# Attention layer: reordered start-up and re-interleaved max-score, K, V and score work across the PE, ACT, DVE and SP streams

A Trainium2 kernel in raw Bass, reviewed for correctness before it was run.

## The reference

~~~python
import numpy as np
import jax
import jax.numpy as jnp
def _softmax(x, axis=-1):
    return jax.nn.softmax(x, axis=axis)
def _gelu(x):
    return jax.nn.gelu(x, approximate=True)
def _silu(x):
    return jax.nn.silu(x)
def _sigmoid(x):
    return jax.nn.sigmoid(x)
def _layernorm(x, axis=-1, eps=1e-5):
    m = jnp.mean(x, axis=axis, keepdims=True)
    v = jnp.var(x, axis=axis, keepdims=True)
    return (x - m) / jnp.sqrt(v + eps)
def _scatter_add(tgt, idx, src, axis=0):
    return tgt.at[idx].add(src)
def _segment_sum(src, seg, n):
    return jax.ops.segment_sum(src, seg, n)
kernel_name = 'mk_adj_resnorm_d2_adj_256_7b468e'
def setup_inputs(seed: int = 0):
    np.random.seed(seed)
    _w = jnp.asarray
    def _rec_inputs():
        import jax
        import jax.numpy as jnp
        _gk = jax.random.key(seed)
        x = -0.0002928 + 1 * jax.random.normal(jax.random.fold_in(_gk, 1), (16, 1024, 256), jnp.float32)
        _w = (1.0 + jnp.arange(1024, dtype=jnp.float32)) ** -0.5
        _w = _w / _w.mean()
        _pij = jnp.clip(0.0078125 * _w[:, None] * _w[None, :], 0.0, 1.0)
        _a = jax.random.uniform(jax.random.fold_in(_gk, 2), (1024, 1024)) < _pij
        _a = jnp.logical_or(_a, jnp.swapaxes(_a, -1, -2))
        _a = jnp.logical_or(_a, jnp.eye(1024, dtype=bool))
        _af = _a.astype(jnp.float32)
        _af = _af * jax.random.uniform(jax.random.fold_in(_gk, 3), (1024, 1024), jnp.float32, 0.05, 5.06092)
        adj = _af
        return x, adj
    x, adj = _rec_inputs()
    def _L0_gnn_setup():
        import jax, jax.numpy as jnp
        import numpy as np
        HEADS = 4
        key = jax.random.key(seed)
        k1, k2, k3 = jax.random.split(key, 3)
        B, N, C = (16, 1024, 256)
        x = jax.random.normal(k1, (B, N, C), dtype=jnp.float32)
        para = jnp.ones((1, C, 32, 32), dtype=jnp.float32)
        adj = jax.random.normal(k2, (N, N), dtype=jnp.float32)
        kv_w = jax.random.normal(k3, (C, 2 * C), dtype=jnp.float32) * 0.02
        return {'x': x, 'para': para, 'adj': adj, 'kv_w': kv_w}
    _L0_gnn_all = _L0_gnn_setup()
    _L0_gnn_in = {k: v for k, v in _L0_gnn_all.items() if k in ('para', 'kv_w', )}
    del _L0_gnn_all
    def _L1_gnn_setup():
        import jax, jax.numpy as jnp
        import numpy as np
        EPS = 1e-05
        def _batchnorm(x, gamma, beta):
            mu = jnp.mean(x, axis=0)
            var = jnp.var(x, axis=0)
            return (x - mu) * jax.lax.rsqrt(var + EPS) * gamma + beta
        key = jax.random.key(seed)
        ks = jax.random.split(key, 4)
        b, n, d, h, o = (32, 2048, 256, 512, 256)
        features = jax.random.normal(ks[0], (b, n, d), dtype=jnp.float32)
        A = jax.random.uniform(ks[1], (n, n), dtype=jnp.float32)
        lim1 = float(np.sqrt(6.0 / (d + h)))
        W1 = jax.random.uniform(ks[2], (h, d), minval=-lim1, maxval=lim1, dtype=jnp.float32)
        b1 = jnp.zeros((h,), jnp.float32)
        lim2 = float(np.sqrt(6.0 / (h + o)))
        W2 = jax.random.uniform(ks[3], (o, h), minval=-lim2, maxval=lim2, dtype=jnp.float32)
        b2 = jnp.zeros((o,), jnp.float32)
        g1 = jnp.ones((h,), jnp.float32)
        be1 = jnp.zeros((h,), jnp.float32)
        g2 = jnp.ones((o,), jnp.float32)
        be2 = jnp.zeros((o,), jnp.float32)
        return {'features': features, 'A': A, 'W1': W1, 'b1': b1, 'g1': g1, 'be1': be1, 'W2': W2, 'b2': b2, 'g2': g2, 'be2': be2}
    _L1_gnn_all = _L1_gnn_setup()
    _L1_gnn_in = {k: v for k, v in _L1_gnn_all.items() if k in ('W1', 'b1', 'g1', 'be1', 'W2', 'b2', 'g2', 'be2', )}
    del _L1_gnn_all
    return {
        "x": x,
        "adj": adj,
        "L0_gnn_para": _L0_gnn_in["para"],
        "L0_gnn_kv_w": _L0_gnn_in["kv_w"],
        "L1_gnn_W1": _L1_gnn_in["W1"],
        "L1_gnn_b1": _L1_gnn_in["b1"],
        "L1_gnn_g1": _L1_gnn_in["g1"],
        "L1_gnn_be1": _L1_gnn_in["be1"],
        "L1_gnn_W2": _L1_gnn_in["W2"],
        "L1_gnn_b2": _L1_gnn_in["b2"],
        "L1_gnn_g2": _L1_gnn_in["g2"],
        "L1_gnn_be2": _L1_gnn_in["be2"],
    }
def reference(x, adj, L0_gnn_para, L0_gnn_kv_w, L1_gnn_W1, L1_gnn_b1, L1_gnn_g1, L1_gnn_be1, L1_gnn_W2, L1_gnn_b2, L1_gnn_g2, L1_gnn_be2):
    import jax
    import jax.numpy as jnp
    def _L0_gnn_ref(x, para, adj, kv_w):
        import jax, jax.numpy as jnp
        import numpy as np
        HEADS = 4
        B, N, C = x.shape
        h = HEADS
        hd = C // h
        fea = jnp.transpose(x, (0, 2, 1))
        c_adj = jnp.mean(fea, axis=1)
        diff = c_adj[:, None, :] - c_adj[:, :, None]
        A = jnp.abs(jnp.abs(jax.nn.sigmoid(diff) - 0.5) - 0.5) * 2.0
        A_s = (A + jnp.transpose(A, (0, 2, 1))) * 0.5
        Wg = adj[None, :, :] * A_s
        g = jnp.einsum('bcn,bnm->bcm', fea, Wg)
        g = jax.nn.relu(g * para.reshape(1, C, N))
        q = jnp.transpose(g, (0, 2, 1)).reshape(B, N, h, hd).transpose(0, 2, 1, 3)
        kv = (x @ kv_w).reshape(B, N, 2, h, hd).transpose(2, 0, 3, 1, 4)
        k, v = (kv[0], kv[1])
        scale = (1.0 + 1e-06) / (np.sqrt(hd) + 1e-06)
        attn = jax.nn.softmax(jnp.einsum('bhnd,bhmd->bhnm', q, k) * scale, axis=-1)
        out = jnp.einsum('bhnm,bhmd->bhnd', attn, v)
        return out.transpose(0, 2, 1, 3).reshape(B, N, C)
    def _L1_gnn_ref(features, A, W1, b1, g1, be1, W2, b2, g2, be2):
        import jax, jax.numpy as jnp
        import numpy as np
        EPS = 1e-05
        def _batchnorm(x, gamma, beta):
            mu = jnp.mean(x, axis=0)
            var = jnp.var(x, axis=0)
            return (x - mu) * jax.lax.rsqrt(var + EPS) * gamma + beta
        b, n, d = features.shape
        A_norm = A + jnp.eye(n, dtype=A.dtype)
        deg = jnp.sum(A_norm, axis=0) + jnp.sum(A_norm, axis=1) - jnp.diagonal(A_norm)
        dinv = jax.lax.rsqrt(deg)
        A_hat = A_norm * dinv[:, None] * dinv[None, :]
        agg = jnp.einsum('nm,bmd->bnd', A_hat, features)
        x = agg.reshape(-1, d)
        h = jax.nn.relu(_batchnorm(x @ W1.T + b1, g1, be1))
        out = h @ W2.T + b2
        out = _batchnorm(out, g2, be2)
        return out.reshape(b, n, -1)
    x = _layernorm(x + _L0_gnn_ref(x, L0_gnn_para, adj, L0_gnn_kv_w), axis=-1)
    x = _layernorm(x + _L1_gnn_ref(x, adj, L1_gnn_W1, L1_gnn_b1, L1_gnn_g1, L1_gnn_be1, L1_gnn_W2, L1_gnn_b2, L1_gnn_g2, L1_gnn_be2), axis=-1)
    return x
_drawn_inputs = setup_inputs
def setup_inputs(seed=0):
    import zlib
    import numpy as np
    out = dict(_drawn_inputs(seed))
    spreads = {'L0_gnn_para': (1.0, 0.2),
     'L1_gnn_b1': (0.0, 0.1),
     'L1_gnn_g1': (1.0, 0.2),
     'L1_gnn_be1': (0.0, 0.1),
     'L1_gnn_b2': (0.0, 0.1),
     'L1_gnn_g2': (1.0, 0.2),
     'L1_gnn_be2': (0.0, 0.1)}
    factors = {}
    for name, (base, spread) in spreads.items():
        noise = np.random.default_rng([zlib.crc32(name.encode()), seed]).standard_normal(out[name].shape)
        drawn = base * np.exp(spread * noise) if base else spread * noise
        out[name] = jnp.asarray(drawn.astype(out[name].dtype))
    for name, factor in factors.items():
        out[name] = (out[name] * factor).astype(out[name].dtype)
    return out
~~~

## The kernel before

This version passed the check below.

Parts that the change does not touch are left out, as marked.

~~~python
import concourse.bass as bass
from concourse import mybir
from contextlib import ExitStack
import itertools
F32 = mybir.dt.float32
F32R = mybir.dt.float32r
ALU = mybir.AluOpType
ACT = mybir.ActivationFunctionType
AX = mybir.AxisListType
P = 128
BANK = 512
HEADS = 4
EPS = 1e-5
def wait(eng, sem, count):
    if isinstance(count, int) and count <= 0:
        return
    eng.wait_ge(sem, count)
def over_batches(eng, n, body):
    body(0, n == 1)
    if n > 2:
        with eng.Fori(1, n - 1) as b:
            body(b, False)
    if n > 1:
        body(n - 1, True)
def row_moments(nc, dve, stats, part, mean, veps, n, part_done, veps_done, base, sign=1.0):
    mean_a, mean_b, sq_a, sq_b = (stats[:, :, k] for k in (1, 4, 2, 5))
    nc.vector.tensor_tensor(part[:, 0, :], mean_a, mean_b, ALU.add).then_inc(part_done, 1)
    nc.vector.tensor_tensor(part[:, 1, :], mean_a, mean_b, ALU.subtract).then_inc(part_done, 1)
    nc.vector.tensor_tensor(part[:, 2, :], sq_a, sq_b, ALU.add).then_inc(part_done, 1)
    wait(dve, part_done, base + 3)
    nc.vector.tensor_scalar(mean, part[:, 0, :], 0.5 * sign, None, ALU.mult).then_inc(part_done, 1)
    nc.vector.tensor_tensor(part[:, 1, :], part[:, 1, :], part[:, 1, :], ALU.mult).then_inc(part_done, 1)
    wait(dve, part_done, base + 5)
    nc.vector.scalar_tensor_tensor(part[:, 2, :], part[:, 2, :], 4.0 / n, part[:, 1, :], ALU.mult, ALU.add)\
        .then_inc(part_done, 1)
    wait(dve, part_done, base + 6)
    nc.vector.tensor_scalar(veps, part[:, 2, :], 0.25, EPS, ALU.mult, ALU.add).then_inc(veps_done, 1)
def attention_layer(nc, x, adj, para, kv_w, sums, x1):
    B, N, C = x.shape
    T = N // P
    CT = C // P
    HD = C // HEADS
    NH = N // BANK
    SCALE = (1.0 + 1e-6) / (HD ** 0.5 + 1e-6)
    WR, DR, AR, PR = 3, 3, 2, 4
    PAIRS = T // 2
    MAX_FIRST = [0, 1, 1, 1]
    MAX_MID = [0, 1, 1, 0]
    MAX_LAST = [1, 1, 1, 0]
    SUM_PAIR, DEN_PAIR, BACK_PAIR = 1, 2, 3
    POOL_ADDS = T - 2
    x_v = x.rearrange("b (p t) c -> b p t c", t=T)
    res_v = x.rearrange("b (t p) c -> b p t c", p=P)
    x1_v = x1.rearrange("b (t p) c -> b p t c", p=P)
    adj_v = adj.rearrange("(p t) m -> t p m", t=T)
    sums_v = sums.rearrange("(p t) -> p t", t=T)
    sums_row = sums.rearrange("(o n) -> o n", o=1).broadcast_to([P, N])
    para_v = para.rearrange("o (c p) h w -> p (o c) (h w)", p=P)
    kvw_v = kv_w.rearrange("(c p) n -> p c n", p=P)
    with ExitStack() as ctx:
        def sb(name, shape, dt=F32):
            return ctx.enter_context(nc.sbuf_tensor(name, shape, dt))
        def pb(name, shape):
            return ctx.enter_context(nc.psum_tensor(name, shape, F32))
        def sem(name):
            return ctx.enter_context(nc.semaphore(name))
        ident = sb("ident", [P, P])
        neg_para = sb("neg_para", [P, CT, N])
        kvw_hi = sb("kvw_hi", [P, CT, 2 * C], F32R)
        kvw_lo = sb("kvw_lo", [P, CT, 2 * C], F32R)
        adj_ring = sb("adj_ring", [P, AR, N])
        scr = sb("scr", [P, DR, N])
# ... lines 73 to 76 left out
        x_lo = sb("x_lo", [P, T, C], F32R)
        xT_hi = sb("xT_hi", [P, CT, N], F32R)
        xT_lo = sb("xT_lo", [P, CT, N], F32R)
        cb = sb("cb", [P, N])
        csum = sb("csum", [P, T])
# ... lines 82 to 122 left out
        def _(sp):
# ... lines 124 to 126 left out
            def load_x(b):
                wait(sp, s["xt_ready"], 2 * b)
                wait(sp, s["x_split"], b)
                sp.dma_start(x32[:, :, :], x_v[b]).then_inc(s["x_in"], 16)
            def spread_sums(b):
                wait(sp, s["xhi_done"], T * (b + 1))
                sp.dma_start(sums_v, csum[:, :]).then_inc(s["sums_out"], 16)
# ... lines 134 to 136 left out
            def copy_kb(b, h):
                wait(sp, s["kh_done"], 4 * b + h + 1)
                if h > 1:
                    wait(sp, s["row_done"], 4 * b + h)
                elif h == 1:
                    wait(sp, s["qh_done"], 4 * b + 1)
                else:
                    wait(sp, s["row_done"], 4 * b)
                sp.dma_start(kb[h % 2][own(h), :].bitcast(F32), ka[h][own(h), :].bitcast(F32))\
                    .then_inc(kb_in[h % 2], 16)
# ... lines 147 to 149 left out
            def store_row(b, h):
                wait(sp, s["row_done"], 4 * b + h + 1)
                r = other(h).start
                sp.dma_start(qb[h][r:r + 1, :].rearrange("o (t p) -> o t p", p=P).bitcast(F32),
# ... lines 154 to 157 left out
            def body(b, last):
# ... lines 159 to 178 left out
                if not last:
                    spread_sums(b + 1)
                store_row(b, 2)
                copy_kb(b, 3)
                store_row(b, 3)
                if not last:
                    load_adj(b + 1, 2)
                    load_adj(b + 1, 3)
                    copy_kb(b + 1, 0)
            load_x(0)
            sp.dma_start(scr[:, 0, :].rearrange("p (c n) -> p c n", c=CT), kvw_v).then_inc(s["kvw_in"], 16)
            load_adj(0, 0)
            load_adj(0, 1)
            sp.dma_start(neg_para[:, :, :], para_v).then_inc(s["para_in"], 16)
            spread_sums(0)
            load_adj(0, 2)
            load_adj(0, 3)
            sp.wait_ge(s["kq_set"], 2 * HEADS)
            copy_kb(0, 0)
            over_batches(sp, B, body)
            store_x1(B - 1)
            wait(sp, s["x1_out"], 16 * B)
        @block.gpsimd
        def _(pool):
            pool.memset(ident[:, :], 0.0).then_inc(s["ident_set"], 1)
            pool.wait_ge(s["ident_set"], 1)
            pool.affine_select(out=ident[:, :], in_=ident[:, :], compare_op=ALU.not_equal, fill=1.0, base=0,
# ... lines 206 to 208 left out
            for k in range(2 + HEADS):
                if k:
                    pool.wait_ge(s["kq_set"], k)
                operand, h = (kb[k], k) if k < 2 else (qb[k - 2], k - 2)
                pool.memset(operand[other(h), :].bitcast(F32), 0.0).then_inc(s["kq_set"], 1)
            for h in range(2):
# ... lines 215 to 240 left out
        def _(act):
            def xt_high(b, half):
                wait(act, s["xt_ready"], 2 * b + half + 1)
                nc.scalar.activation(xT_hi[:, :, half * BANK:(half + 1) * BANK], mx_ps[:, :, :], ACT.Copy)\
                    .then_inc(s["xth_done"], 1)
            def distance(b, n):
                if n == 0:
                    wait(act, s["cb_in"], 16 * (b + 1))
# ... lines 249 to 251 left out
                nc.scalar.activation(scr[:, n % DR, :], cb[:, :], ACT.Abs, bias=csum[:, n:n + 1], scale=-1.0)\
                    .then_inc(s["abs_done"], 1)
            def tanh_half(b, n):
                wait(act, s["abs_done"], 8 * b + n + 1)
                d = scr[:, n % DR, :]
                nc.scalar.activation(d, d, ACT.Tanh, scale=0.5 / C).then_inc(s["tanh_done"], 1)
            def w_high(b, n):
                wait(act, s["w_done"], 8 * b + n + 1)
                wait(act, s["g_step"], 8 * b if n < WR else 8 * b + n - WR + 1)
                nc.scalar.activation(w_hi[:, n % WR, :], scr[:, n % DR, :], ACT.Copy).then_inc(s["whi_done"], 1)
            def k_high(b, h):
                wait(act, s["k_ready"], 2 * b + h // 2 + 1)
                src = (mx_ps, pv_ps)[h // 2]
                nc.scalar.activation(ka[h][own(h), :], src[own(h), :, :].rearrange("p a n -> p (a n)"), ACT.Copy)\
# ... lines 266 to 273 left out
            def exponential(b, h, i):
# ... lines 275 to 279 left out
                elif i == PR - 1:
                    wait(act, s["acc_done"], 4 * b + h)
                else:
                    wait(act, s["pool_added"], POOL_ADDS * (4 * b + h) + max(1, i - PR))
                nc.scalar.activation(probs[:, i % PR, :], sc_ps[:, t % 2, :], ACT.Exp, scale=SCALE)\
                    .then_inc(s["exp_done"], 1)
            def head_copy(b, h):
                wait(act, s["pv_done"], 32 * b + 8 * h + 8)
                wait(act, s["back_ready"], 4 * b + h - 1)
                wait(act, s["denT_ready"], 4 * b + h)
                nc.scalar.activation(heads_t[:, h % 2, :], pv_ps[:, h % 2, :], ACT.Copy).then_inc(s["copied_out"], 1)
            def den_copy(b, h):
                wait(act, s["sum_ready"], 4 * b + h + 1)
                wait(act, s["back_ready"], 4 * b + h)
                nc.scalar.activation(heads_t[:, (h + 1) % 2, :], pv_ps[:, h % 2, :], ACT.Copy)\
                    .then_inc(s["den_copied"], 1)
            def normalise(b):
# ... lines 297 to 300 left out
                last.then_inc(s["res_done"], 1)
            def x_high(b, tiles):
                wait(act, s["x_in"], 16 * (b + 1))
                wait(act, s["g_step"], 8 * b)
                wait(act, s["sums_out"], 16 * b)
                for n in tiles:
                    nc.scalar.activation(x_hi[:, n, :], x32[:, n, :], ACT.Copy, accum_out=csum[:, n:n + 1])\
                        .then_inc(s["xhi_done"], 1)
            def prepare(b, h, p):
                if h == 0 and p:
                    x_high(b, (range(0, 3), range(3, 6), range(6, 8))[p - 1])
                if h == 2 and p:
                    distance(b, p - 1)
                    tanh_half(b, p - 1)
                if (h, p) == (3, 0):
                    xt_high(b, 0)
                if (h, p) == (3, 1):
                    w_high(b, 0)
                    xt_high(b, 1)
                    w_high(b, 1)
                if (h, p) == (3, 2):
                    w_high(b, 2)
                    distance(b, 3)
                    tanh_half(b, 3)
                    k_high(b, 0)
                    k_high(b, 1)
            def body(b, last):
                before = not isinstance(b, int) or b > 0
                if before:
                    head_copy(b - 1, HEADS - 1)
                distance(b, 4)
                tanh_half(b, 4)
                w_high(b, 3)
                if before:
                    den_copy(b - 1, HEADS - 1)
                distance(b, 5)
                tanh_half(b, 5)
                w_high(b, 4)
                distance(b, 6)
                tanh_half(b, 6)
                w_high(b, 5)
                distance(b, 7)
                tanh_half(b, 7)
                w_high(b, 6)
                w_high(b, 7)
                q_high(b, 0)
                q_high(b, 1)
                v_copy(b, 0)
                k_high(b, 2)
                k_high(b, 3)
                q_high(b, 2)
                q_high(b, 3)
                if before:
                    normalise(b - 1)
                v_copy(b, 1)
                for h in range(HEADS):
                    for p in range(PAIRS):
                        exponential(b, h, 2 * p)
                        exponential(b, h, 2 * p + 1)
                        if not last:
                            prepare(b + 1, h, p)
                        if h and p == 0:
                            head_copy(b, h - 1)
                        if h and p == SUM_PAIR:
                            den_copy(b, h - 1)
            act.wait_ge(s["consts_set"], 3)
            for h in range(HEADS):
                for p in range(PAIRS):
                    prepare(0, h, p)
            over_batches(act, B, body)
            head_copy(B - 1, HEADS - 1)
            den_copy(B - 1, HEADS - 1)
            normalise(B - 1)
        @block.vector
        def _(dve):
            dve.memset(ones[:, :], 1.0).then_inc(s["consts_set"], 1)
            kvw32 = scr[:, 0, :].rearrange("p (c n) -> p c n", c=CT)
            dve.wait_ge(s["kvw_in"], 16)
            nc.vector.tensor_copy(kvw_hi[:, :, :], kvw32).then_inc(s["consts_set"], 1)
            dve.wait_ge(s["consts_set"], 2)
            nc.vector.tensor_tensor(kvw_lo[:, :, :], kvw32, kvw_hi[:, :, :].bitcast(F32), ALU.subtract)\
                .then_inc(s["consts_set"], 1)
            def split_x(b):
                wait(dve, s["xhi_done"], T * (b + 1))
                nc.vector.tensor_tensor(x_lo[:, :, :], x32[:, :, :], x_hi[:, :, :].bitcast(F32), ALU.subtract)\
                    .then_inc(s["x_split"], 1)
            def xt_low(b, half):
                wait(dve, s["xth_done"], 2 * b + half + 1)
                cols = slice(half * BANK, (half + 1) * BANK)
                nc.vector.tensor_tensor(xT_lo[:, :, cols], mx_ps[:, :, :], xT_hi[:, :, cols].bitcast(F32),
                                        ALU.subtract).then_inc(s["xtl_done"], 1)
            def weigh(b, n):
                wait(dve, s["tanh_done"], 8 * b + n + 1)
                wait(dve, adj_in[n % AR], 16 * (4 * b + n // AR + 1))
# ... lines 395 to 406 left out
            def q_times_para(b, c):
# ... lines 408 to 411 left out
                nc.vector.tensor_tensor(scr[:, c, :], sc_ps[:, c, :], neg_para[:, c, :], ALU.mult)\
                    .then_inc(s["qt_done"], 1)
            def q_low(b, h):
                wait(dve, s["qh_done"], 4 * b + h + 1)
                nc.vector.scalar_tensor_tensor(qb[h][own(h), :], scr[own(h), h // 2, :], 0.0,
                                               qa[h][own(h), :].bitcast(F32), ALU.max, ALU.subtract)\
                    .then_inc(s["ql_done"], 1)
            def maxima(b, h, tiles):
                for n in tiles:
                    count = 16 * (4 * b + h) + 2 * n
# ... lines 422 to 426 left out
                    for nh in range(NH):
                        wait(dve, s["mx_ready"], count + nh + 1)
                        nc.vector.tensor_reduce(mx2[:, nh, n:n + 1], mx_ps[:, nh, :], AX.X, ALU.max)\
                            .then_inc(s["max_done"], 1)
# ... lines 431 to 434 left out
            def maxima_row(b, h):
                wait(dve, s["rowT_ready"], 4 * b + h + 1)
                wait(dve, s["row_in"], 16 * (4 * b + h))
                src = (mx_ps if h else sc_ps)[0:T, 0, 0:P]
                nc.vector.tensor_scalar(row[:, :], src, -1.0, None, ALU.mult).then_inc(s["row_done"], 1)
            def add_last(b, h):
                wait(dve, s["exp_done"], 32 * b + 8 * h + 8)
# ... lines 442 to 464 left out
            def moments(b):
                wait(dve, s["stats_done"], T * (b + 1))
                row_moments(nc, dve, stats, part, neg_mean[:, :], veps[:, :], C, s["mv_done"], s["veps_done"], 6 * b,
                            sign=-1.0)
            def body(b, last):
                before = not isinstance(b, int) or b > 0
                if before:
                    add_last(b - 1, HEADS - 1)
                weigh(b, 4)
                w_low(b, 3)
                weigh(b, 5)
                w_low(b, 4)
                if before:
                    invert_sums(b - 1, HEADS - 1)
                weigh(b, 6)
                w_low(b, 5)
                if before:
                    add_head(b - 1, HEADS - 1)
                weigh(b, 7)
                w_low(b, 6)
                w_low(b, 7)
                if before:
                    row_stats(b - 1)
                if before:
                    moments(b - 1)
                q_times_para(b, 0)
                q_times_para(b, 1)
                maxima(b, 0, range(T))
                maxima_row(b, 0)
                q_low(b, 0)
                k_low(b, 2)
                k_low(b, 3)
                maxima(b, 1, range(0, 4))
                q_low(b, 1)
                maxima(b, 1, range(4, T))
                maxima_row(b, 1)
                for h in (1, 2):
                    q_low(b, h + 1)
                    maxima(b, h + 1, range(0, 1))
                    add_last(b, h - 1)
                    maxima(b, h + 1, range(1, 4))
                    if h == 1 and not last:
                        split_x(b + 1)
                    maxima(b, h + 1, range(4, 7))
                    invert_sums(b, h - 1)
                    maxima(b, h + 1, range(7, T))
                    maxima_row(b, h + 1)
                    add_head(b, h - 1)
                    if h == 2 and not last:
                        weigh(b + 1, 0)
                add_last(b, 2)
                if not last:
                    weigh(b + 1, 1)
                    xt_low(b + 1, 0)
                    w_low(b + 1, 0)
                    weigh(b + 1, 2)
                    xt_low(b + 1, 1)
                    w_low(b + 1, 1)
                invert_sums(b, 2)
                if not last:
                    w_low(b + 1, 2)
                    weigh(b + 1, 3)
                    k_low(b + 1, 0)
                    k_low(b + 1, 1)
                add_head(b, 2)
            split_x(0)
            for n in range(3):
                weigh(0, n)
            xt_low(0, 0)
            w_low(0, 0)
            xt_low(0, 1)
            w_low(0, 1)
            w_low(0, 2)
            weigh(0, 3)
            k_low(0, 0)
            k_low(0, 1)
            dve.wait_ge(s["para_in"], 16)
            nc.vector.tensor_scalar(neg_para[:, :, :], neg_para[:, :, :], -1.0, None, ALU.mult)\
                .then_inc(s["consts_set"], 1)
            dve.wait_ge(s["consts_set"], 4)
            over_batches(dve, B, body)
            add_last(B - 1, HEADS - 1)
            invert_sums(B - 1, HEADS - 1)
            add_head(B - 1, HEADS - 1)
            row_stats(B - 1)
            moments(B - 1)
        @block.tensor
        def _(pe):
            def product(out, terms):
                for k, (lhsT, rhs) in enumerate(terms):
                    ins = nc.tensor.matmul(out, lhsT, rhs, start=k == 0, stop=k == len(terms) - 1)
                return ins
            def split_terms(pairs):
                out = []
                for (a_hi, a_lo), (b_hi, b_lo) in pairs:
                    out += [(a_hi, b_hi), (a_lo, b_hi), (a_hi, b_lo)]
                return out
            def transpose_x(b, half):
                wait(pe, s["x_in"], 16 * (b + 1))
                wait(pe, s["xtl_done"], 2 * b + half)
                wait(pe, s["row_done"], 4 * b)
                for c in range(CT):
                    for q in range(4):
                        ins = nc.tensor.transpose(mx_ps[:, c, q * P:(q + 1) * P],
                                                  x32[:, 4 * half + q, c * P:(c + 1) * P], ident[:, :])
                ins.then_inc(s["xt_ready"], 1)
            def k_product(b, c, halves=range(NH)):
                if c == 0:
                    wait(pe, s["xtl_done"], 2 * b + 2)
                    wait(pe, s["row_done"], 4 * b)
                else:
                    wait(pe, s["res_added"], 4 * b)
                out = (mx_ps, pv_ps)[c]
                ws = slice(c * P, (c + 1) * P)
                for nh in halves:
                    cols = slice(nh * BANK, (nh + 1) * BANK)
                    ins = product(out[:, nh, :], split_terms(
                        [((kvw_hi[:, k, ws], kvw_lo[:, k, ws]), (xT_hi[:, k, cols], xT_lo[:, k, cols]))
                         for k in range(CT)]))
                if nh == NH - 1:
                    ins.then_inc(s["k_ready"], 1)
            def v_product(b, j, tiles=range(4)):
                if j == 0:
                    wait(pe, s["kl_done"], 4 * b + 2)
                else:
                    wait(pe, s["v_evac"], 2 * b + 1)
                for m in tiles:
                    rows = slice((4 * j + m) * P, (4 * j + m + 1) * P)
                    ins = product(mx_ps[:, m // 2, (m % 2) * C:(m % 2 + 1) * C], split_terms(
                        [((xT_hi[:, k, rows], xT_lo[:, k, rows]), (kvw_hi[:, k, C:2 * C], kvw_lo[:, k, C:2 * C]))
                         for k in range(CT)]))
                if m == 3:
                    ins.then_inc(s["v_ready"], 1)
            def g_product(b):
# ... lines 599 to 601 left out
                for n in range(T):
                    wait(pe, s["wlo_done"], 8 * b + n + 1)
                    for c in range(CT):
                        ch = slice(c * P, (c + 1) * P)
                        for nh in range(NH):
                            cols = slice(nh * BANK, (nh + 1) * BANK)
                            terms = split_terms([((x_hi[:, n, ch], x_lo[:, n, ch]),
                                                  (w_hi[:, n % WR, cols], w_lo[:, n % WR, cols]))])
                            for k, (lhsT, rhs) in enumerate(terms):
                                ins = nc.tensor.matmul(sc_ps[:, c, cols], lhsT, rhs,
                                                       start=n == 0 and k == 0, stop=n == T - 1 and k == 2)
                        if n == T - 1 and c == 0:
# ... lines 614 to 619 left out
                    if before and n == 3:
                        transpose_back(b - 1, HEADS - 1)
            def max_scores(b, h, n):
                if h == 0:
                    if n == 0:
# ... lines 625 to 630 left out
                elif n == 0:
                    wait(pe, s["row_done"], 4 * b + h)
                    wait(pe, qa_in[h], 16 * (b + 1))
                    wait(pe, s["kl_done"], 4 * b + h + 1)
                    if h == 1:
                        wait(pe, s["v_evac"], 2 * b + 2)
                for nh in range(NH):
                    if h and n:
                        wait(pe, s["max_done"], 16 * (4 * b + h) + 2 * (n - 1) + nh + 1)
                    out = mx_ps[:, nh, :] if h else sc_ps[:, n % 2, nh * BANK:(nh + 1) * BANK]
                    rows = slice(0, P) if h else own(h)
                    nc.tensor.matmul(out, qa[h][rows, n * P:(n + 1) * P], ka[h][rows, nh * BANK:(nh + 1) * BANK],
                                     start=True, stop=True).then_inc(s["mx_ready"], 1)
            def transpose_maxima(b, h):
# ... lines 645 to 648 left out
                out = (mx_ps if h else sc_ps)[0:T, 0, 0:P]
                nc.tensor.transpose(out, mxs[:, :], ident[:, :]).then_inc(s["rowT_ready"], 1)
            def scores(b, h, i, parts=(0, 1)):
                t = 8 * h + i
                if 0 in parts:
                    wait(pe, s["exp_done"], 32 * b + t - 1)
                    if t < 2:
                        wait(pe, s["qt_done"], 2 * b + t + 1)
                        wait(pe, s["row_done"], 4 * b + 1)
                    if i == 0:
                        wait(pe, qa_in[h], 16 * (b + 1))
# ... lines 660 to 673 left out
            def values(b, h, i):
# ... lines 675 to 679 left out
                elif i == 0:
                    wait(pe, s["res_added"], 4 * b + h - 1)
                for nh in range(NH):
                    ins = nc.tensor.matmul(pv_ps[nh * HD:(nh + 1) * HD, h % 2, :], v[:, i, h * HD:(h + 1) * HD],
                                           probs[:, i % PR, nh * BANK:(nh + 1) * BANK],
                                           start=i == 0, stop=i == T - 1)
                ins.then_inc(s["pv_done"], 1)
            def sum_up(b, h):
                wait(pe, s["acc_done"], 4 * b + h + 1)
                wait(pe, s["copied_out"], 4 * b + h + 1)
                for nh in range(NH):
                    ins = nc.tensor.matmul(pv_ps[nh * HD:(nh + 1) * HD, h % 2, :], ones[:, :],
                                           psum[:, h % 2, nh * BANK:(nh + 1) * BANK], start=True, stop=True)
                ins.then_inc(s["sum_ready"], 1)
            def transpose_sums(b, h):
                wait(pe, s["den_copied"], 4 * b + h + 1)
                for q in range(4):
                    ins = nc.tensor.transpose(pv_ps[:, h % 2, q * P:(q + 1) * P], heads_t[:, (h + 1) % 2, q * P:(q + 1) * P],
                                              ident[:, :])
                ins.then_inc(s["denT_ready"], 1)
            def transpose_back(b, h):
                wait(pe, s["rden_done"], 4 * b + h + 1)
                for q in range(4):
                    ins = nc.tensor.transpose(pv_ps[:, h % 2, q * P:(q + 1) * P],
                                              heads_t[:, h % 2, q * P:(q + 1) * P], ident[:, :])
                ins.then_inc(s["back_ready"], 1)
            def prepare(b, h, p):
                if (h, p) == (3, 0):
                    transpose_x(b, 0)
                if (h, p) == (3, 1):
                    transpose_x(b, 1)
                if (h, p) == (3, 2):
                    k_product(b, 0)
            def body(b, last):
                g_product(b)
                v_product(b, 0, [0, 1])
                max_scores(b, 0, 0)
                max_scores(b, 0, 1)
                v_product(b, 0, [2, 3])
                max_scores(b, 0, 2)
                k_product(b, 1, [0])
                max_scores(b, 0, 3)
                k_product(b, 1, [1])
                max_scores(b, 0, 4)
                max_scores(b, 0, 5)
                v_product(b, 1, [0, 1])
                max_scores(b, 0, 6)
                max_scores(b, 0, 7)
                v_product(b, 1, [2])
                transpose_maxima(b, 0)
                v_product(b, 1, [3])
                scores(b, 0, 0, [0])
                scores(b, 0, 1, [0])
                for h in range(HEADS):
                    more = h + 1 < HEADS
                    tiles = iter(range(T))
                    def maxes(count):
                        for n in itertools.islice(tiles, count if more else 0):
                            max_scores(b, h + 1, n)
                    for p in range(PAIRS):
                        i = 2 * p
                        maxes(MAX_FIRST[p])
                        if p == 0:
                            for part in (0, 1) if h else (1,):
                                scores(b, h, i, [part])
                                scores(b, h, i + 1, [part])
                        else:
                            scores(b, h, i)
                            maxes(MAX_MID[p])
                            scores(b, h, i + 1)
                        maxes(MAX_LAST[p])
                        if h and p == DEN_PAIR:
                            transpose_sums(b, h - 1)
                        if more and p == PAIRS - 1:
                            transpose_maxima(b, h + 1)
                        if h and p == BACK_PAIR:
                            transpose_back(b, h - 1)
                        if not last:
                            prepare(b + 1, h, p)
                        if h and p == SUM_PAIR:
                            sum_up(b, h - 1)
                        if p:
                            values(b, h, i - 2)
                            values(b, h, i - 1)
                        elif h:
                            values(b, h - 1, T - 2)
                            values(b, h - 1, T - 1)
                values(b, HEADS - 1, T - 2)
                values(b, HEADS - 1, T - 1)
            pe.wait_ge(s["ident_set"], 3)
            pe.wait_ge(s["consts_set"], 3)
            for h in range(HEADS):
                for p in range(PAIRS):
                    prepare(0, h, p)
            pe.wait_ge(s["kq_set"], 2 * HEADS)
            over_batches(pe, B, body)
            sum_up(B - 1, HEADS - 1)
            transpose_sums(B - 1, HEADS - 1)
            transpose_back(B - 1, HEADS - 1)
def aggregate_layer(nc, x1, adj, w1, b1, g1, be1, w2, ident, pre, w2_hi, w2_lo, scale1, shift1, pre1):
    B, N, C = x1.shape
    H = w1.shape[0]
    T, CT, HT, NH = N // P, C // P, H // P, N // BANK
    x1_v = x1.rearrange("b (t p) c -> b p t c", p=P)
    adj_v = adj.rearrange("(t p) m -> p t m", p=P)
    w1_v = w1.rearrange("(t p) c -> p t c", p=P)
    w2_v = w2.rearrange("(t p) h -> p t h", p=P)
    pre1_v = pre1.rearrange("b (t p) n -> b p t n", p=P)
    OT = w2.shape[0] // P
    with ExitStack() as ctx:
        def sb(name, shape, dt=F32):
            return ctx.enter_context(nc.sbuf_tensor(name, shape, dt))
        def pb(name, shape):
            return ctx.enter_context(nc.psum_tensor(name, shape, F32))
        def sem(name):
            return ctx.enter_context(nc.semaphore(name))
# ... lines 796 to 839 left out
        def _(sp):
# ... lines 841 to 848 left out
            def pair(g, last):
                if last:
                    return
                for e in range(2):
                    for j in range(NH):
                        wait(sp, s["pre_done"], 8 * (2 * g + e) + 4 * j + 4)
                        cols = slice(j * BANK, (j + 1) * BANK)
                        sp.dma_start(pre1_v[2 * g + e][:, :, cols], pre[:, e, :, cols]).then_inc(pre_out[e], 16)
                    load(2 * g + e + 2, e)
            load(0, 0)
# ... lines 859 to 1008 left out
        def _(pe):
# ... lines 1010 to 1039 left out
            def first_aggregate():
                for m in range(T):
                    pe.wait_ge(s["atl_odd" if m % 2 else "atl_even"], m // 2 + 1)
                    for j in range(NH):
                        cols = slice(j * BANK, (j + 1) * BANK)
# ... lines 1045 to 1086 left out
def output_layer(nc, pre1, x1, b2, g2, be2, hid, w2_hi, w2_lo, scale1, shift1, scale2, shift2, pre2, y, x1_in):
    B, H, N = pre1.shape
    O = w2_hi.shape[2]
    HT, OT, NH = H // P, O // P, N // BANK
    pre1_v = pre1.rearrange("b (t p) n -> b p t n", p=P)
    x1_v = x1.rearrange("b (t p) c -> b p t c", p=P)
    R = len(x1_in)
    with ExitStack() as ctx:
        def sb(name, shape, dt=F32):
            return ctx.enter_context(nc.sbuf_tensor(name, shape, dt))
        def sem(name):
            return ctx.enter_context(nc.semaphore(name))
# ... lines 1099 to 1108 left out
        out_ps = ctx.enter_context(nc.psum_tensor("out_ps", [P, NH, OT, BANK], F32))
# ... lines 1110 to 1115 left out
        def _(sp):
            def load(b, e, j):
                wait(sp, s["hl_done"], 2 * b + j - 3)
                cols = slice(j * BANK, (j + 1) * BANK)
                sp.dma_start(hid[:, e, :, cols], pre1_v[stored(b, B)][:, :, cols]).then_inc(pre_in[e][j], 16)
            def pair(g, last):
                if not last:
# ... lines 1123 to 1129 left out
            for r in range(R):
                wait(sp, s["hl_done"], 2 * B - 2 if r < R // 2 else 2 * B)
                sp.dma_start(y[:, r, :, :], x1_v[stored(r, B)]).then_inc(x1_in[r], 16)
        @block.gpsimd
# ... lines 1134 to 1161 left out
        def _(dve):
            def split(b, e, j):
                cols = slice(j * BANK, (j + 1) * BANK)
                wait(dve, s["relu_done"], 8 * b + 4 * j + 4)
                wait(dve, s["out_ready"], 2 * b + j - 1)
                nc.vector.tensor_copy(hid_hi[:, :, cols], hid[:, e, :, cols]).then_inc(s["hh_done"], 1)
                wait(dve, s["hh_done"], 2 * b + j + 1)
                nc.vector.tensor_tensor(hid_lo[:, :, cols], hid[:, e, :, cols], hid_hi[:, :, cols].bitcast(F32),
# ... lines 1170 to 1218 left out
def final_layer(nc, x1, pre2, ident, scale2, shift2, y, x1_in, out):
    B, N, C = x1.shape
    T, CT, NH = N // P, C // P, N // BANK
    R = len(x1_in)
    x1_v = x1.rearrange("b (t p) c -> b p t c", p=P)
    out_v = out.rearrange("b (t p) c -> b p t c", p=P)
    with ExitStack() as ctx:
        def sb(name, shape, dt=F32):
            return ctx.enter_context(nc.sbuf_tensor(name, shape, dt))
        def sem(name):
            return ctx.enter_context(nc.semaphore(name))
# ... lines 1230 to 1237 left out
        z_ps = ctx.enter_context(nc.psum_tensor("z_ps", [P, 2, T, C], F32))
# ... lines 1239 to 1329 left out
def program(nc, x, adj, para, kv_w, w1, b1, g1, be1, w2, b2, g2, be2, out):
    B, N, C = x.shape
    H, O = w1.shape[0], w2.shape[0]
    x1 = nc.dram_tensor("x1_scratch", [B, N, C], F32).ap()
    sums = nc.dram_tensor("sums_scratch", [N], F32).ap()
    pre1 = nc.dram_tensor("pre1_scratch", [B, H, N], F32).ap()
    attention_layer(nc, x, adj, para, kv_w, sums, x1)
    with ExitStack() as ctx:
        scale1 = ctx.enter_context(nc.sbuf_tensor("scale1", [P, H // P], F32))
        shift1 = ctx.enter_context(nc.sbuf_tensor("shift1", [P, H // P], F32))
        scale2 = ctx.enter_context(nc.sbuf_tensor("scale2", [P, O // P], F32))
        shift2 = ctx.enter_context(nc.sbuf_tensor("shift2", [P, O // P], F32))
        ident = ctx.enter_context(nc.sbuf_tensor("ident_1", [P, P], F32))
        w2_hi = ctx.enter_context(nc.sbuf_tensor("w2_hi", [P, H // P, O], F32R))
        w2_lo = ctx.enter_context(nc.sbuf_tensor("w2_lo", [P, H // P, O], F32R))
        pre = ctx.enter_context(nc.sbuf_tensor("pre", [P, 2, H // P, N], F32))
        y = pre[:, :, :, :].rearrange("p e t n -> p (e t n)").rearrange("p (r t c) -> p r t c", t=N // P, c=C)
        x1_in = [ctx.enter_context(nc.semaphore(f"d_x1_in{r}")) for r in range(4)]
        aggregate_layer(nc, x1, adj, w1, b1, g1, be1, w2, ident, pre, w2_hi, w2_lo, scale1, shift1, pre1)
        pre2 = ctx.enter_context(nc.sbuf_tensor("pre2", [P, O // P, B * (N // BANK), BANK], F32))
        output_layer(nc, pre1, x1, b2, g2, be2, pre, w2_hi, w2_lo, scale1, shift1, scale2, shift2, pre2, y, x1_in)
        final_layer(nc, x1, pre2, ident, scale2, shift2, y, x1_in, out)
_INS = ['x', 'adj', 'L0_gnn_para', 'L0_gnn_kv_w', 'L1_gnn_W1', 'L1_gnn_b1', 'L1_gnn_g1', 'L1_gnn_be1',
        'L1_gnn_W2', 'L1_gnn_b2', 'L1_gnn_g2', 'L1_gnn_be2']
def kernel(**inputs):
# ... lines 1355 to 1360 left out
    for name in _INS:
        a = _np.ascontiguousarray(inputs[name])
        arrays[f"in_{name}_dram"] = a
        args.append(nc.dram_tensor(f"in_{name}_dram", a.shape, _mybir.dt.from_np(a.dtype), kind="ExternalInput").ap())
    args.append(nc.dram_tensor("out_0_dram", arrays["in_x_dram"].shape, _mybir.dt.float32,
# ... lines 1366 to 1370 left out
~~~

## The change

The change aims to keep TensorE busy through the attention layer. The first batch gets its own start-up order: x is split, transposed and projected first, and the adjacency weights follow tile by tile. Inside a batch, the second half of the K product is cut into pieces of three matmuls placed between head 0's max-score tiles. The next head's max-score tiles are spread differently over the score pairs, with one placement for head 0 and another for heads 1 and 2, and the VectorE order follows.

~~~diff
--- before.py
+++ after.py
@@ -44,9 +44,9 @@
     SCALE = (1.0 + 1e-6) / (HD ** 0.5 + 1e-6)
     WR, DR, AR, PR = 3, 3, 2, 4
     PAIRS = T // 2
     MAX_FIRST = [0, 1, 1, 1]
-    MAX_MID = [0, 1, 1, 0]
+    MAX_MID = [1, 0, 1, 0]
     MAX_LAST = [1, 1, 1, 0]
     SUM_PAIR, DEN_PAIR, BACK_PAIR = 1, 2, 3
     POOL_ADDS = T - 2
     x_v = x.rearrange("b (p t) c -> b p t c", t=T)
@@ -188,10 +188,10 @@
             load_x(0)
             sp.dma_start(scr[:, 0, :].rearrange("p (c n) -> p c n", c=CT), kvw_v).then_inc(s["kvw_in"], 16)
             load_adj(0, 0)
             load_adj(0, 1)
+            spread_sums(0)
             sp.dma_start(neg_para[:, :, :], para_v).then_inc(s["para_in"], 16)
-            spread_sums(0)
             load_adj(0, 2)
             load_adj(0, 3)
             sp.wait_ge(s["kq_set"], 2 * HEADS)
             copy_kb(0, 0)
@@ -313,10 +313,10 @@
                     distance(b, p - 1)
                     tanh_half(b, p - 1)
                 if (h, p) == (3, 0):
                     xt_high(b, 0)
+                    w_high(b, 0)
                 if (h, p) == (3, 1):
-                    w_high(b, 0)
                     xt_high(b, 1)
                     w_high(b, 1)
                 if (h, p) == (3, 2):
                     w_high(b, 2)
@@ -362,12 +362,25 @@
                         if h and p == 0:
                             head_copy(b, h - 1)
                         if h and p == SUM_PAIR:
                             den_copy(b, h - 1)
+            x_high(0, range(T))
+            xt_high(0, 0)
+            xt_high(0, 1)
             act.wait_ge(s["consts_set"], 3)
-            for h in range(HEADS):
-                for p in range(PAIRS):
-                    prepare(0, h, p)
+            distance(0, 0)
+            tanh_half(0, 0)
+            distance(0, 1)
+            tanh_half(0, 1)
+            w_high(0, 0)
+            distance(0, 2)
+            tanh_half(0, 2)
+            w_high(0, 1)
+            k_high(0, 0)
+            k_high(0, 1)
+            w_high(0, 2)
+            distance(0, 3)
+            tanh_half(0, 3)
             over_batches(act, B, body)
             head_copy(B - 1, HEADS - 1)
             den_copy(B - 1, HEADS - 1)
             normalise(B - 1)
@@ -491,19 +504,22 @@
                 q_times_para(b, 1)
                 maxima(b, 0, range(T))
                 maxima_row(b, 0)
                 q_low(b, 0)
+                maxima(b, 1, range(0, 1))
                 k_low(b, 2)
+                maxima(b, 1, range(1, 2))
                 k_low(b, 3)
-                maxima(b, 1, range(0, 4))
+                maxima(b, 1, range(2, 5))
                 q_low(b, 1)
-                maxima(b, 1, range(4, T))
+                maxima(b, 1, range(5, T))
                 maxima_row(b, 1)
                 for h in (1, 2):
-                    q_low(b, h + 1)
                     maxima(b, h + 1, range(0, 1))
                     add_last(b, h - 1)
-                    maxima(b, h + 1, range(1, 4))
+                    maxima(b, h + 1, range(1, 2))
+                    q_low(b, h + 1)
+                    maxima(b, h + 1, range(2, 4))
                     if h == 1 and not last:
                         split_x(b + 1)
                     maxima(b, h + 1, range(4, 7))
                     invert_sums(b, h - 1)
@@ -516,25 +532,26 @@
                 if not last:
                     weigh(b + 1, 1)
                     xt_low(b + 1, 0)
                     w_low(b + 1, 0)
+                    xt_low(b + 1, 1)
                     weigh(b + 1, 2)
-                    xt_low(b + 1, 1)
                     w_low(b + 1, 1)
                 invert_sums(b, 2)
                 if not last:
                     w_low(b + 1, 2)
                     weigh(b + 1, 3)
                     k_low(b + 1, 0)
                     k_low(b + 1, 1)
                 add_head(b, 2)
+            xt_low(0, 0)
+            xt_low(0, 1)
             split_x(0)
-            for n in range(3):
-                weigh(0, n)
-            xt_low(0, 0)
+            weigh(0, 0)
             w_low(0, 0)
-            xt_low(0, 1)
+            weigh(0, 1)
             w_low(0, 1)
+            weigh(0, 2)
             w_low(0, 2)
             weigh(0, 3)
             k_low(0, 0)
             k_low(0, 1)
@@ -567,22 +584,27 @@
                     for q in range(4):
                         ins = nc.tensor.transpose(mx_ps[:, c, q * P:(q + 1) * P],
                                                   x32[:, 4 * half + q, c * P:(c + 1) * P], ident[:, :])
                 ins.then_inc(s["xt_ready"], 1)
-            def k_product(b, c, halves=range(NH)):
-                if c == 0:
-                    wait(pe, s["xtl_done"], 2 * b + 2)
-                    wait(pe, s["row_done"], 4 * b)
-                else:
+            def k_terms(c, nh):
+                ws = slice(c * P, (c + 1) * P)
+                cols = slice(nh * BANK, (nh + 1) * BANK)
+                return split_terms([((kvw_hi[:, k, ws], kvw_lo[:, k, ws]), (xT_hi[:, k, cols], xT_lo[:, k, cols]))
+                                    for k in range(CT)])
+            def k_product(b):
+                wait(pe, s["xtl_done"], 2 * b + 2)
+                wait(pe, s["row_done"], 4 * b)
+                for nh in range(NH):
+                    ins = product(mx_ps[:, nh, :], k_terms(0, nh))
+                ins.then_inc(s["k_ready"], 1)
+            def k_piece(b, nh, piece):
+                if nh == 0 and piece == 0:
                     wait(pe, s["res_added"], 4 * b)
-                out = (mx_ps, pv_ps)[c]
-                ws = slice(c * P, (c + 1) * P)
-                for nh in halves:
-                    cols = slice(nh * BANK, (nh + 1) * BANK)
-                    ins = product(out[:, nh, :], split_terms(
-                        [((kvw_hi[:, k, ws], kvw_lo[:, k, ws]), (xT_hi[:, k, cols], xT_lo[:, k, cols]))
-                         for k in range(CT)]))
-                if nh == NH - 1:
+                terms = k_terms(1, nh)
+                for k in range(3 * piece, 3 * piece + 3):
+                    lhsT, rhs = terms[k]
+                    ins = nc.tensor.matmul(pv_ps[:, nh, :], lhsT, rhs, start=k == 0, stop=k == len(terms) - 1)
+                if nh == NH - 1 and piece == 1:
                     ins.then_inc(s["k_ready"], 1)
             def v_product(b, j, tiles=range(4)):
                 if j == 0:
                     wait(pe, s["kl_done"], 4 * b + 2)
@@ -708,27 +730,25 @@
                     transpose_x(b, 0)
                 if (h, p) == (3, 1):
                     transpose_x(b, 1)
                 if (h, p) == (3, 2):
-                    k_product(b, 0)
+                    k_product(b)
             def body(b, last):
                 g_product(b)
                 v_product(b, 0, [0, 1])
                 max_scores(b, 0, 0)
                 max_scores(b, 0, 1)
-                v_product(b, 0, [2, 3])
+                v_product(b, 0, [2])
                 max_scores(b, 0, 2)
-                k_product(b, 1, [0])
+                v_product(b, 0, [3])
                 max_scores(b, 0, 3)
-                k_product(b, 1, [1])
-                max_scores(b, 0, 4)
-                max_scores(b, 0, 5)
+                for nh in range(NH):
+                    for piece in range(2):
+                        k_piece(b, nh, piece)
+                        max_scores(b, 0, 4 + 2 * nh + piece)
                 v_product(b, 1, [0, 1])
-                max_scores(b, 0, 6)
-                max_scores(b, 0, 7)
-                v_product(b, 1, [2])
                 transpose_maxima(b, 0)
-                v_product(b, 1, [3])
+                v_product(b, 1, [2, 3])
                 scores(b, 0, 0, [0])
                 scores(b, 0, 1, [0])
                 for h in range(HEADS):
                     more = h + 1 < HEADS
@@ -739,14 +759,17 @@
                     for p in range(PAIRS):
                         i = 2 * p
                         maxes(MAX_FIRST[p])
                         if p == 0:
-                            for part in (0, 1) if h else (1,):
-                                scores(b, h, i, [part])
-                                scores(b, h, i + 1, [part])
+                            if h:
+                                scores(b, h, i, [0])
+                                scores(b, h, i + 1, [0])
+                                maxes(MAX_MID[p])
+                            scores(b, h, i, [1])
+                            scores(b, h, i + 1, [1])
                         else:
                             scores(b, h, i)
-                            maxes(MAX_MID[p])
+                            maxes(MAX_MID[p] if h else 2 - p // 2 - MAX_FIRST[p])
                             scores(b, h, i + 1)
                         maxes(MAX_LAST[p])
                         if h and p == DEN_PAIR:
                             transpose_sums(b, h - 1)
@@ -766,12 +789,12 @@
                             values(b, h - 1, T - 1)
                 values(b, HEADS - 1, T - 2)
                 values(b, HEADS - 1, T - 1)
             pe.wait_ge(s["ident_set"], 3)
+            transpose_x(0, 0)
+            transpose_x(0, 1)
             pe.wait_ge(s["consts_set"], 3)
-            for h in range(HEADS):
-                for p in range(PAIRS):
-                    prepare(0, h, p)
+            k_product(0)
             pe.wait_ge(s["kq_set"], 2 * HEADS)
             over_batches(pe, B, body)
             sum_up(B - 1, HEADS - 1)
             transpose_sums(B - 1, HEADS - 1)
~~~

## The check

The check is the build for the chip, then a run in the instruction-level simulator with its race detector on. The run must end, and the outputs must be finite and agree with the reference within bounds. The ways it can end:

A. it passes
B. a data race: two accesses to the same memory (SBUF, PSUM or DRAM) that nothing orders, a PSUM bank conflict among them
C. a semaphore race: a wait that different increments can meet, or an increment or clear that is not ordered with a wait and can change what the wait sees
D. deadlock or hang: instructions wait on each other for ever, whether the build finds the cycle, the simulator stops, or the run times out
E. NaN or inf turns up in an output or on the way
F. wrong values: finite, but they differ from the reference by more than the check allows
G. a read of memory that was never written or still holds another tile's data, or an access out of bounds
H. the build refuses the kernel: no space, an operand or instruction that the hardware rules do not allow, or a check of the builder such as low-precision accumulation
I. the chip stops the program with an error

## The review, before the run

**Max-score tile counts (least trusted).** `maxes(count)` draws from `tiles = iter(range(T))`, so each head with `more` true must draw exactly T = 8 tiles for head h+1. No other call issues those tiles: the calls ahead of the head loop all have h = 0.

For h = 1 and 2, the draws are as follows.
- p=0: first 0, mid 1, last 1.
- p=1: first 1, mid 0, last 1.
- p=2: first 1, mid 1, last 1.
- p=3: first 1, mid 0, last 0.

The total is 8, which is right.

For h = 0, the p=0 branch skips `maxes(MAX_MID[p])`. The other pairs use `2 - p // 2 - MAX_FIRST[p]`.
- p=0: first 0, last 1, giving tile 0.
- p=1: first 1, mid 2-0-1 = 1, last 1, giving tiles 1 to 3.
- p=2: first 1, mid 2-1-1 = 0, last 1, giving tiles 4 and 5.
- p=3: first 1, mid 2-1-1 = 0, last 0, giving tile 6.

The total is 7, so `max_scores(b, 1, 7)` is never issued. The old table gave mids 1, 1, 0 for p = 1, 2, 3 and a total of 8.

**What the shortfall does in batch 0.** Each `max_scores` adds 2 to `mx_ready`. Head 0 brings it to 16, and seven tiles of head 1 bring it to 30. On VectorE, `maxima(b, 1, range(5, T))` reaches n = 7 with count = 16 + 14 = 30 and waits for `mx_ready` ≥ 31.

TensorE next runs `transpose_maxima(b, 1)`, which reads `mxs`. Its wait is among the omitted lines, but it has to cover the last maxima. Even if it did not, `max_scores(b, 2, 0)` waits for `row_done` ≥ 2. That comes from `maxima_row(b, 1)`, queued behind the stuck VectorE wait. TensorE therefore cannot raise `mx_ready` to 31, and the two engines wait on each other. ACT, SP and Pool then stall behind them.

**Does anything fail earlier?**
- Start-up `mx_ps`: `transpose_x(0,0)`, `xt_high`, `xt_low`, `transpose_x(0,1)` are chained by `xt_ready`, `xth_done`, `xtl_done`. `k_product` waits for `xtl_done` ≥ 2. Safe.
- `scr[:, 0, :]` first holds kv_w. ACT still waits for `consts_set` ≥ 3 before `distance(0, 0)`. Moving `x_high` and `xt_high` ahead of that wait writes only `x_hi`, `csum` and `xT_hi`. Safe.
- SP: `spread_sums(0)` now precedes the para load and waits for `xhi_done` ≥ 8. ACT supplies that from `x_in` alone. `neg_para` is still guarded by `para_in`. Safe.
- Weights at start-up: ACT issues tanh 1 before `w_high(0,0)` and tanh 2 before `w_high(0,1)`. VectorE alternates `weigh` and `w_low`, so each wait has an earlier producer. The tile 3 reuse of scr slot 0 comes after `w_low(0,0)`. No cycle.
- `k_piece`: six terms split 3 + 3, start at k = 0 and stop at k = 5, in one `pv_ps` bank per nh. The max scores between them write `sc_ps`, so no accumulation flag is disturbed. `k_ready` is raised once, as before.
- `v_product` tile order still raises `v_ready` at m = 3 in each half, and `v_evac` guards the second half.
- `maxima(b, 1, 0)` ahead of `k_low(b, 2)`: tile 0 of head 1 needs `kl_done` ≥ 2, `v_evac` ≥ 2, `row_done` ≥ 1 and `qa_in[1]` ≥ 16, none of which needs `k_low(b, 2)`. `k_low(b, 3)` comes before `maxima` tile 2, so `pv_ps` is read before TensorE reaches `values(b, 0, 0)`. Safe.
- Numerics and shapes: the same products in the same term order. No operand shape or dtype changes.

The later reorderings (`q_low(b, h + 1)`, `xt_low(b + 1, 1)`, `w_high(b, 0)`) lie past the point where execution stops.

Chances: A 2%, B 2%, C 1%, D 92%, E 0.5%, F 1%, G 0.5%, H 0.5%, I 0.5%.

Forecast: D

## The result

The version deadlocked.

~~~text
DeadlockException: Deadlock detected!
simulate(): machine quiescent with 27 timeline(s) still parked — deadlock:
  core 0 I-1759: parked on SemWait { wait: SyncWait { sync_type: semaphore, id: 116, ant_name: Some("mx_ready"), wait_mode: sem_ge_imm, wait_value: Some(31), wait_reg: None }, receive_overhead_ns: 7 }
  core 0 I-1761: parked on DeviceAcquire { device: Engine { engine: DVE, component: WAIT_STAGE }, role: OTHER, parts: DeviceParts { mask: 65535, mode: 0 } }
  core 0 I-1763: parked on DeviceAcquire { device: Engine { engine: DVE, component: WAIT_STAGE }, role: OTHER, parts: DeviceParts { mask: 65535, mode: 0 } }
  core 0 I-1765: parked on DeviceAcquire { device: Engine { engine: DVE, component: WAIT_STAGE }, role: OTHER, parts: DeviceParts { mask: 65535, mode: 0 } }
  core 0 I-3026: parked on DeviceAcquire { device: Engine { engine: PE, component: WAIT_STAGE }, role: OTHER, parts: DeviceParts { mask: 65535, mode: 0 } }
  core 0 I-3026: parked on SemWait { wait: SyncWait { sync_type: semaphore, id: 137, ant_name: Some("merged"), wait_mode: sem_ge_imm, wait_value: Some(1), wait_reg: None }, receive_overhead_ns: 29 }
  core 0 I-3028: parked on DeviceAcquire { device: Engine { engine: PE, component: WAIT_STAGE }, role: OTHER, parts: DeviceParts { mask: 65535, mode: 0 } }
  core 0 I-3029: parked on DeviceAcquire { device: Engine { engine: PE, component: WAIT_STAGE }, role: OTHER, parts: DeviceParts { mask: 65535, mode: 0 } }
  core 0 I-3031: parked on DeviceAcquire { device: Engine { engine: PE, component: WAIT_STAGE }, role: OTHER, parts: DeviceParts { mask: 65535, mode: 0 } }
  core 0 I-3032: parked on DeviceAcquire { device: Engine { engine: PE, component: WAIT_STAGE }, role: OTHER, parts: DeviceParts { mask: 65535, mode: 0 } }
  core 0 I-3035: parked on DeviceAcquire { device: Engine { engine: PE, component: WAIT_STAGE }, role: OTHER, parts: DeviceParts { mask: 65535, mode: 0 } }
  core 0 I-325: parked on SemWait { wait: SyncWait { sync_type: semaphore, id: 127, ant_name: Some("exp_done"), wait_mode: sem_ge_imm, wait_value: Some(10), wait_reg: None }, receive_overhead_ns: 35 }
  core 0 I-327: parked on DeviceAcquire { device: Engine { engine: Pool, component: WAIT_STAGE }, role: OTHER, parts: DeviceParts { mask: 65535, mode: 0 } }
  core 0 I-787: parked on SemWait { wait: SyncWait { sync_type: semaphore, id: 117, ant_name: Some("st_ready"), wait_mode: sem_ge_imm, wait_value: Some(9), wait_reg: None }, receive_overhead_ns: 4 }
[cut]
~~~

## The repair

A later version passed the same check. Against the failing version:

~~~diff
--- before.py
+++ after.py
@@ -39,19 +39,19 @@
     B, N, C = x.shape
     T = N // P
     CT = C // P
     HD = C // HEADS
     NH = N // BANK
     SCALE = (1.0 + 1e-6) / (HD ** 0.5 + 1e-6)
     WR, DR, AR, PR = 3, 3, 2, 4
     PAIRS = T // 2
     MAX_FIRST = [0, 1, 1, 1]
-    MAX_MID = [1, 0, 1, 0]
+    MAX_MID = [[0, 1, 1, 0], [1, 0, 1, 0], [1, 0, 1, 0]]
     MAX_LAST = [1, 1, 1, 0]
     SUM_PAIR, DEN_PAIR, BACK_PAIR = 1, 2, 3
     POOL_ADDS = T - 2
     x_v = x.rearrange("b (p t) c -> b p t c", t=T)
     res_v = x.rearrange("b (t p) c -> b p t c", p=P)
     x1_v = x1.rearrange("b (t p) c -> b p t c", p=P)
     adj_v = adj.rearrange("(p t) m -> t p m", t=T)
     sums_v = sums.rearrange("(p t) -> p t", t=T)
     sums_row = sums.rearrange("(o n) -> o n", o=1).broadcast_to([P, N])
@@ -757,24 +757,24 @@
                         for n in itertools.islice(tiles, count if more else 0):
                             max_scores(b, h + 1, n)
                     for p in range(PAIRS):
                         i = 2 * p
                         maxes(MAX_FIRST[p])
                         if p == 0:
                             if h:
                                 scores(b, h, i, [0])
                                 scores(b, h, i + 1, [0])
-                                maxes(MAX_MID[p])
+                                maxes(MAX_MID[h][p] if more else 0)
                             scores(b, h, i, [1])
                             scores(b, h, i + 1, [1])
                         else:
                             scores(b, h, i)
-                            maxes(MAX_MID[p] if h else 2 - p // 2 - MAX_FIRST[p])
+                            maxes(MAX_MID[h][p] if more else 0)
                             scores(b, h, i + 1)
                         maxes(MAX_LAST[p])
                         if h and p == DEN_PAIR:
                             transpose_sums(b, h - 1)
                         if more and p == PAIRS - 1:
                             transpose_maxima(b, h + 1)
                         if h and p == BACK_PAIR:
                             transpose_back(b, h - 1)
                         if not last:
~~~

## Which parts matter

Each of these was run through the same check:

- only the part of the repair at lines 48 to 48 (from `MAX_MID = [1, 0, 1, 0]`) of the failing version: was refused by the build ("ValueError: Stop argument for islice() must be None or an integer: 0 <= x <= sys.maxsize. /   line 798, in _: over_batches(pe, B, body) /   line 19, in over_batches: body(0, n == 1)")
- the repair without its part at lines 766 to 766 (from `maxes(MAX_MID[p])`) of the failing version: was refused by the build ("ValueError: Stop argument for islice() must be None or an integer: 0 <= x <= sys.maxsize. /   line 798, in _: over_batches(pe, B, body) /   line 19, in over_batches: body(0, n == 1)")
- the repair without its part at lines 771 to 771 (from `maxes(MAX_MID[p] if h else 2 - p // 2 - MAX_FIRST[p])`) of the failing version: was refused by the build ("ValueError: Stop argument for islice() must be None or an integer: 0 <= x <= sys.maxsize. /   line 798, in _: over_batches(pe, B, body) /   line 19, in over_batches: body(0, n == 1)")

## Why

The fault is the count handed to `maxes` for head 0 on the pairs after the first: `maxes(MAX_MID[p] if h else 2 - p // 2 - MAX_FIRST[p])`. In TensorE's `body`, while it works on head h, it must issue all T = 8 max-score tiles of head h+1, drawn from `tiles = iter(range(T))`.

For h = 0 the draws (first + mid + last) are as follows.
- p=0: 0 + none + 1, which is tile 0.
- p=1: 1 + (2-0-1 = 1) + 1, which is tiles 1 to 3.
- p=2: 1 + (2-1-1 = 0) + 1, which is tiles 4 and 5.
- p=3: 1 + (2-1-1 = 0) + 0, which is tile 6.

That makes seven. Tile 7 stays in the iterator, and the next head makes a new one, so nothing complains at build. The old table had mid 1 at p = 2 and reached eight. For h = 1 and 2 the new table also totals eight.

Each `max_scores` call raises `mx_ready` by 2. In batch 0, head 0 brings it to 16 and the seven tiles of head 1 bring it to 30. VectorE's `maxima(b, 1, range(5, T))` reaches n = 7 with count = 16 + 14 = 30 and waits for 31. That is the first parked entry in the dump: `mx_ready`, `wait_value: Some(31)`.

In TensorE's code order, the next instruction that can raise `mx_ready` is in `max_scores(b, 2, 0)`, in head 1's first pair. Between tile 6 and it come the last two `scores` tiles of head 0, `transpose_maxima(b, 1)`, two `values` calls and the first parts of `scores(b, 1, 0)` and `scores(b, 1, 1)`. `max_scores(b, 2, 0)` itself waits for `row_done` ≥ 2, which only `maxima_row(b, 1)` supplies, and that is queued on VectorE behind the stuck wait. So the cycle closes whatever the omitted waits are.

The dump shows TensorE stopped earlier than that, on `merged` ≥ 1. VectorE is already past `maxima_row(b, 0)`, so `transpose_maxima(b, 0)` has run. The place that fits is `transpose_maxima(b, 1)`, but its wait lines are left out, so this is an inference. The waits on `st_ready` ≥ 9 and `exp_done` ≥ 10 fit a machine that finished head 0's eight score tiles and never began head 1's.

The repair changes one number that is used. For h = 0 and p = 2 the mid count goes from 0 to 1, through the row `[0, 1, 1, 0]` and the changed call in the `else` branch. Head 0 then draws 0+1, 1+1+1, 1+1+1 and 1+0+0, which is eight. This is a cure: the missing tile is issued and the same check passes.

The rows for heads 1 and 2 equal the failing version's `[1, 0, 1, 0]`. The edit at p = 0 yields the same counts as before, and it is needed only because the table is now nested. The guard `if more else 0` keeps h = 3 from indexing past three rows.

The three part runs do not separate value from form. All were refused by `islice` because some call still received a list. They show that the nested table needs both changed calls, not which number matters; the arithmetic shows that. A smaller edit, not run, would keep the flat table and write `maxes(MAX_MID[p] if h else [0, 1, 1, 0][p])`.

The start-up reorder, the split K product, and the new VectorE order are unchanged in the passing version, so they did not cause the stop.

## On a chip

It would hang on a chip too: the increments that would take `mx_ready` to 31 lie behind waits that VectorE's stuck queue must satisfy, so the wait is never met. This rests on the code, and on the Trainium skill's "Debugging Trainium Hangs", which lists unsatisfiable semaphore waits as a cause of kernel hangs; no chip run is shown.

## The review in hindsight

The review was right, in cause and letter. The deciding step was evaluating `2 - p // 2 - MAX_FIRST[p]` for each p and summing with `MAX_FIRST` and `MAX_LAST` to get 7 against `range(T)`. It then carried that to `mx_ready` 30 against a wait of 31, the number the tool printed.

It also handled the left-out wait in `transpose_maxima` well, by showing that `max_scores(b, 2, 0)` closes the cycle through `row_done` in any case. The dump has TensorE stopped before that, on `merged`, which fits its first alternative.

One limit is that it set aside the later reorderings as lying "past the point where execution stops" and did not trace them. That did not matter for a first failure, and the repaired version passed with those lines unchanged.

## What to carry to other kernels

When a change redistributes work drawn from an iterator by per-step counts, add the counts up for every branch and every head, and compare the total with what the consumer waits for. `islice` over an iterator that is later replaced drops leftovers without any error; here the shortfall appeared as a semaphore wait that is never met. Where a formula replaces a table, write out its value at each index where it is used beside the old entries: here one such entry differed, by one.
